# A change to a kernel

A Trainium2 kernel in raw Bass. Each change is traced through the code before it is run; then its result is given, and at the end why.

## The inputs

The reference program's inputs, by name, type and shape:

~~~text
L0_attn_x: float32 [8, 512, 512]
L0_attn_Wq: float32 [512, 2048]
L0_attn_Wk: float32 [512, 2048]
L0_attn_Wv: float32 [512, 2048]
L0_attn_Wg: float32 [512, 48]
L0_attn_Wo: float32 [2048, 512]
L0_ffn_W_r: float32 [512, 1]
L0_ffn_b_r: float32 [1]
L0_ffn_W1: float32 [512, 2048]
L0_ffn_b1: float32 [2048]
L0_ffn_W2: float32 [2048, 512]
L0_ffn_b2: float32 [512]
L0_ffn_position_ids: int32 [4, 1024]
L0_ffn_cache_position: int32 [1024]
~~~

## The kernel

This version passes the check below. Parts that the changes do not touch are left out, as marked.

~~~python
import numpy as np
import concourse.bass as bass
from concourse import mybir
from concourse.alu_op_type import AluOpType as ALU
B, N, D = 8, 512, 512
H, HD = 16, 128
BS = 64
NB = N // BS
WIN = 64
DFF = 4 * 512
# ... lines 11 to 16 stand in the diff
FT = DFF // P
EARLY = 6
BASE = 10000.0
F32, F32R, BF16 = mybir.dt.float32, mybir.dt.float32r, mybir.dt.bfloat16
ACT = mybir.ActivationFunctionType
# ... lines 22 to 27 left out
def consts():
    half = HD // 2
    inv = (np.float32(1.0) / np.float32(BASE) ** (np.arange(half, dtype=np.float32) / np.float32(half))).astype(np.float32)
    th = (np.arange(N, dtype=np.float32)[:, None] * inv[None, :]).astype(np.float32)
    cos, sin = np.cos(th).T.astype(np.float32), np.sin(th).T.astype(np.float32)
    cosk = np.concatenate([cos, cos])
    sink = np.concatenate([-sin, sin])
    rope = np.stack([cosk, sink], 1)
    p = np.arange(P)
    ident = np.eye(P)
    causal = np.where(p[None, :] <= p[:, None], 0.0, -NEG)
    c = np.arange(P + WIN)
    window = np.where((c[None, :] <= p[:, None] + WIN) & (c[None, :] >= p[:, None]), 0.0, -NEG)
    q = p[:, None] + P * np.arange(T)[None, :]
    ends = (np.arange(NB) + 1) * BS - 1
    cmask = np.where(q[:, :, None] >= ends, 0.0, NEG)
    some = (q >= ends[0]) / BS
    before = np.where(p[:, None] < p[None, :], 1.0, 0.0)
# ... lines 46 to 52 stand in the diff
for _n, _w in (("ident", P), ("window", P + WIN), ("cmask", T * NB), ("some", T)):
    MISC[_n] = (_at, _at + _w)
    _at += _w
MISCW = _at
class Region:
    def __init__(self, nc, at):
        self.nc, self.at = nc, at
    def __call__(self, name, shape, dt=F32):
# ... lines 61 to 63 left out
        t = self.nc.alloc_sbuf_tensor_at(name, shape, dt, offset=self.at)
        self.at += -(-n // 32) * 32
        return t
def f32(ap):
    return ap.bitcast(F32)
def build(nc, x, wq, wk, wv, wg, wo, wr, br, w1, b1, w2, b2, rope_d, misc_d, late_d, out):
# ... lines 70 to 76 left out
    banks = [nc.alloc_psum_tensor(f"bank{i}", [P, 512], F32) for i in range(8)]
    o_dram = nc.dram_tensor("o_scratch", [H * B, P, N], F32, kind="Internal").ap()
    def m(name):
        a, b = MISC[name]
        return misc[:, a:b]
# ... lines 82 to 87 left out
    chunks = Chunks(nc, Region(nc, xt_at), wo, o_dram)
    attend(nc, phase, banks, m, gates, gates_full, xt_hi, xt_lo, weights, rope_d, misc_d, o_dram, gates_dram, chunks)
    project_and_route(nc, xt_at, chunks, banks, m, late_d, x, wr, br, w1, b1, w2, b2, out)
class Weights:
    def __init__(self, nc, r, wq, wk, wv):
        self.nc = nc
        self.at = r.at
# ... lines 95 to 105 left out
    def load(self, sp, p, k, s):
        sp.dma_start(self.raw[k][s][:], self.dram[k][:, :, bass.ds(p * (2 * HD) + s * HD, HD)]).then_inc(self.loaded[k][s], 16)
    def load_v(self, sp, p):
        if not (isinstance(p, int) and p == 0):
            sp.wait_ge(self.v_split, p * 2)
        sp.dma_start(self.v_raw[:], self.dram[2][:, :, bass.ds(p * (2 * HD), 2 * HD)]).then_inc(self.v_loaded, 16)
    def high(self, act, p, k, s):
        act.wait_ge(self.loaded[k][s], p * 16 + 16)
        self.nc.scalar.activation(self.hi[k][s][:], self.raw[k][s][:], ACT.Copy).then_inc(self.split[k][s], 1)
    def high_v(self, act, p):
        act.wait_ge(self.v_loaded, p * 16 + 16)
        self.nc.scalar.activation(self.v_hi[:], self.v_raw[:], ACT.Copy).then_inc(self.v_split, 1)
    def low(self, eng, ops, p, k, s):
        eng.wait_ge(self.split[k][s], p * 2 + 1)
        ops.tensor_tensor(self.lo[k][s][:], self.raw[k][s][:], f32(self.hi[k][s][:]), ALU.subtract).then_inc(self.split[k][s], 1)
    def low_v(self, eng, ops, p):
        eng.wait_ge(self.v_split, p * 2 + 1)
        ops.tensor_tensor(self.v_lo[:], self.v_raw[:], f32(self.v_hi[:]), ALU.subtract).then_inc(self.v_split, 1)
def normalise(nc, phase, banks, misc, m, gates, xt_hi, xt_lo, x, wg, misc_d, weights):
# ... lines 125 to 137 left out
    S = nc.alloc_semaphore
# ... lines 139 to 148 left out
    with nc.Block() as block:
# ... lines 150 to 165 left out
        def _(pool):
            g = nc.gpsimd
            def refine(i):
                pool.wait_ge(inverted, i + 1)
                g.tensor_tensor(yy[:, i], y[:, i], y[:, i], ALU.mult).then_inc(newton, 1)
                pool.wait_ge(newton, i * NN + 1)
                g.tensor_tensor(yy[:, i], yy[:, i], ve[:, i], ALU.mult).then_inc(newton, 1)
                pool.wait_ge(newton, i * NN + 2)
                g.tensor_scalar(yy[:, i], yy[:, i], -0.5, 1.5, ALU.mult, ALU.add).then_inc(newton, 1)
                pool.wait_ge(newton, i * NN + 3)
                g.tensor_tensor(y[:, i], yy[:, i], y[:, i], ALU.mult).then_inc(newton, 1)
                pool.wait_ge(newton, i * NN + 4)
                g.tensor_scalar(minus[:, i], y[:, i], -1.0, None, ALU.mult).then_inc(newton, 1)
                pool.wait_ge(newton, i * NN + 5)
                g.tensor_tensor(minus[:, i], minus[:, i], mv[:, i, :, 0], ALU.mult).then_inc(newton, 1)
# ... lines 181 to 184 left out
            g.tensor_tensor(wg_lo[:], wg_raw, f32(wg_hi[:]), ALU.subtract).then_inc(wg_split, 1)
# ... lines 186 to 191 left out
        def _(dve):
            v = nc.vector
            def measure(i):
# ... lines 195 to 204 left out
                v.tensor_scalar(ve[:, i], mv[:, i, :, 1], EPS, None, ALU.add).then_inc(ve_ready, 1)
# ... lines 206 to 208 left out
            def low(i):
                for c in range(C):
                    dve.wait_ge(xt_hi_ready, i * C + c + 1)
                    v.tensor_tensor(xt_lo[:, i, c, :], xbank(i, c)[:, :], f32(xt_hi[:, i, c, :]), ALU.subtract).then_inc(xt_lo_ready, 1)
# ... lines 213 to 224 left out
        def _(act):
# ... lines 226 to 233 left out
            def high(i):
                for c in range(C):
                    act.wait_ge(xt_transposed, i * C + c + 1)
                    nc.scalar.activation(xt_hi[:, i, c, :], xbank(i, c)[:, :], ACT.Copy).then_inc(xt_hi_ready, 1)
            def copy_gates(i):
# ... lines 239 to 241 left out
                nc.scalar.activation(ge[i % 2][:], banks[6][:, :], ACT.Copy).then_inc(g_copied, 1)
            def place_gates(i):
                act.wait_ge(g_turned, i + 1)
                turned = banks[7][:, :].rearrange("p (t q) -> p t q", t=T)[:, :, 0:3 * H].rearrange("p t (r g s) -> p s t r g", r=3, s=2)
                for s in range(2):
                    nc.scalar.activation(gates_v[:, i, s], turned[:, s], ACT.Copy).then_inc(g_placed, 1)
# ... lines 248 to 251 left out
            nc.scalar.activation(wg_hi[:], wg_raw, ACT.Copy).then_inc(wg_split, 1)
# ... lines 253 to 276 left out
                        last = nc.tensor.transpose(xbank(i, c)[:, t * P:(t + 1) * P], xin[i % NX][:, t, c * P:(c + 1) * P], m("ident"))
# ... lines 278 to 292 left out
                    last = nc.tensor.transpose(banks[7][:, t * P:(t + 1) * P], ge[i % 2][:, t * P:(t + 1) * P], m("ident"))
# ... lines 294 to 305 left out
def attend(nc, phase, banks, m, gates, gates_full, xt_hi, xt_lo, weights, rope_d, misc_d, o_dram, gates_dram, chunks):
# ... lines 307 to 330 left out
    S = nc.alloc_semaphore
# ... lines 332 to 374 left out
    with nc.Block() as block:
        @block.sync
        def _(sp):
# ... lines 378 to 381 left out
            def store(p, k, j):
                u = unit(p, k, j)
                if j < 3:
                    p, k = (p, k - 1) if not (isinstance(k, int) and k == 0) else (p - 1, 3)
                    j += 4
                j -= 3
                sp.wait_ge(out_evacuated, u - 1)
                sp.dma_start(o_dram[bass.ds(p * PAIR + k * 2 + (j % 2) * B + j // 2, 1)].rearrange("o p n -> p (o n)"), o_sb[:])\
                    .then_inc(out_slot_free, 16)
# ... lines 391 to 397 left out
            def body(p, k, j, project=True, output=True, gate=False, ahead=False, split=False):
                u = unit(p, k, j)
                if output:
                    store(p, k, j)
                if project:
                    swap(u, 0)
                if gate:
                    load_gates(p)
                if split is not False:
                    sp.wait_ge(projected[0], split * PAIR - 1 + j % 2)
                    weights.load(sp, split, 0, j % 2)
                if project:
                    if output:
                        sp.wait_ge(out_slot_free, (u - 2) * 16 + 16)
                    swap(u, 1)
                if split is not False:
                    sp.wait_ge(projected[1], split * PAIR - 1 + j % 2)
                    weights.load(sp, split, 1, j % 2)
                if ahead is not False:
                    weights.load_v(sp, ahead)
# ... lines 418 to 451 left out
        def _(pool):
# ... lines 453 to 460 left out
            def low(u, k):
                pool.wait_ge(hi_done[k], u + 1)
                nc.gpsimd.tensor_tensor(qk_lo[k][:], s_full[k][:], f32(qk_hi[k][:]), ALU.subtract).then_inc(lo_done[k], 1)
            def body(p, k, j, split=False):
                u = unit(p, k, j)
                turn(u, 0)
                turn(u, 1)
                low(u, 0)
                low(u, 1)
                if split is not False:
                    if j % 2:
                        weights.low_v(pool, nc.gpsimd, split)
                    weights.low(pool, nc.gpsimd, split, 1, j % 2)
# ... lines 474 to 490 left out
        def _(pe):
# ... lines 492 to 499 left out
            def project_values(b, s):
                for i in range(2):
                    out = banks[7][:, :].rearrange("p (a i d) -> p i a d", a=2, i=2)[:, i]
                    at = (2 * s + i) * P
# ... lines 504 to 510 left out
            def body(p, k, j, project=True, score=True, end=True):
                u = unit(p, k, j)
                begun = isinstance(u, int) and u == 0
# ... lines 514 to 536 left out
                if end:
# ... lines 538 to 540 left out
                    for g, js in enumerate(((0,), (1,), (2, 3))):
                        if project and g:
                            pe.wait_ge(evacuated[2 - g], u + 1)
                        at = 0
# ... lines 545 to 555 left out
                if end:
# ... lines 557 to 559 left out
                    for i in range(T):
# ... lines 561 to 564 left out
                        slot = value_slot((j - 2) % 4, i)
# ... lines 566 to 585 left out
        def _(act):
# ... lines 587 to 592 left out
            def high(u, k):
# ... lines 594 to 596 left out
                nc.scalar.activation(qk_hi[k][:], s_full[k][:], ACT.Copy).then_inc(hi_done[k], 1)
            def pt_high(u, g):
                w = (512, 384, 384)[g]
                act.wait_ge(pt_ready, (u - 2) * 3 + g + 1)
                nc.scalar.activation(pt_hi[:, PTOFF[g]:PTOFF[g] + w], banks[PT_BANK[g]][:, 0:w], ACT.Copy).then_inc(pt_hi_done, 1)
# ... lines 602 to 611 left out
            def output_out(u):
                act.wait_ge(out_ready, u - 2)
                act.wait_ge(out_slot_free, (u - 3) * 16 + 16)
                nc.scalar.activation(o_sb[:], banks[6][:, :], ACT.Copy).then_inc(out_evacuated, 1)
# ... lines 616 to 621 left out
            def values_high(u, j):
                act.wait_ge(projected[2], u)
                a, b = value_slots((j - 1) % 4)
                nc.scalar.activation(v_hi[:, a:b + 1:b - a].rearrange("p a i d -> p a (i d)"),
                                     banks[7][:, :].rearrange("p (a n) -> p a n", a=2), ACT.Copy).then_inc(v_hi_done, 1)
            def body(p, k, j, project=True, score=True, end=True, values=True, output=True, split=False):
                u = unit(p, k, j)
                if output:
                    output_out(u)
                if project:
                    evacuate(u, 0)
                if end:
                    mix_far(u - 2, 2)
                    mix_far(u - 2, 1)
                if values:
                    values_high(u, j)
                if project:
                    evacuate(u, 1)
                if end:
                    for g in range(3):
                        pt_high(u, g)
                if score:
                    exp_of_row(u, 3)
                    exp_of_window(u, 3)
                if project:
                    high(u, 0)
                if split is not False:
                    weights.high(act, split, 0, j % 2)
                if score:
                    exp_of_row(u, 2)
                    exp_of_window(u, 2)
                    exp_of_row(u, 1)
                    exp_of_window(u, 1)
                    act.wait_ge(cmp_step, (u - 1) * NC + 3)
                    nc.scalar.activation(sc, sc, ACT.Exp).then_inc(exp_cmp, 1)
                    exp_of_row(u, 0)
                    exp_of_window(u, 0)
                if project:
                    high(u, 1)
                if split is not False:
                    if j % 2:
                        act.wait_ge(projected[2], split * PAIR)
                        weights.high_v(act, split)
                    weights.high(act, split, 1, j % 2)
# ... lines 666 to 688 left out
        def _(dve):
            def read(v, t):
# ... lines 691 to 695 left out
                nc.vector.tensor_tensor_reduce(out=win[:, t, lo:], in0=n[:, k0:k1], in1=m("window")[:, lo:], scale=1.0, scalar=3e38,
                                               op0=ALU.add, op1=ALU.min, accum_out=shift2[:, t:t + 1]).then_inc(win_masked, 1)
                nc.vector.reduce_sum(sc[:, t, 0:nb], n[:, 0:nb * BS].rearrange("p (n s) -> p n s", s=BS), AX.X).then_inc(row_read, 1)
            def mask(v, t):
                block = banks[t][:, t * P:(t + 1) * P]
                dve.wait_ge(scores_ready, v * T + scored_at[t])
                nc.vector.tensor_tensor(block, block, causal[:], ALU.add).then_inc(causal_masked, 1)
            def pt_low(u, g):
                w = (512, 384, 384)[g]
                dve.wait_ge(pt_hi_done, (u - 2) * 3 + g + 1)
                nc.vector.tensor_tensor(pt_lo[:, PTOFF[g]:PTOFF[g] + w], banks[PT_BANK[g]][:, 0:w],
                                        f32(pt_hi[:, PTOFF[g]:PTOFF[g] + w]), ALU.subtract).then_inc(pt_lo_done, 1)
            def mix(t, part, to):
                b0, b1 = part
# ... lines 710 to 721 left out
            def mix_window(v, t):
                lo, k0, k1 = near(t)
                dve.wait_ge(near_mixed, v * T + mixed_at[t])
                nc.vector.scalar_tensor_tensor(out=probs[:, E1OFF[t] + k0:E1OFF[t] + k1], in0=win[:, t, lo:], scalar=coef[:, 2, t:t + 1],
                                               in1=banks[t][:, k0:k1], op0=ALU.mult, op1=ALU.add).then_inc(probs_ready, 1)
            def values_low(u, j):
                a, b = value_slots(j)
                dve.wait_ge(v_hi_done, u + 1)
                nc.vector.tensor_tensor(v_lo[:, a:b + 1:b - a].rearrange("p a i d -> p a (i d)"),
                                        banks[7][:, :].rearrange("p (a n) -> p a n", a=2),
                                        f32(v_hi[:, a:b + 1:b - a]).rearrange("p a i d -> p a (i d)"), ALU.subtract).then_inc(v_lo_done, 1)
            def body(p, k, j, project=True, score=True, end=True, split=False):
# ... lines 734 to 743 left out
                if score:
# ... lines 745 to 749 left out
                    nc.vector.scalar_tensor_tensor(out=sc, in0=sc, scalar=-1.0 / BS,
                                                   in1=m("cmask").rearrange("p (t n) -> p t n", n=NB),
                                                   op0=ALU.mult, op1=ALU.add).then_inc(cmp_step, 1)
# ... lines 753 to 755 left out
                    nc.vector.tensor_tensor(sc, sc, mc[:].rearrange("p (t o) -> p t o", o=1).to_broadcast([P, T, NB]),
                                            ALU.subtract).then_inc(cmp_step, 1)
# ... lines 758 to 764 left out
                    nc.vector.tensor_tensor(coef[:, 0:2], rc[:, 0:2], gate[:, 0:2], ALU.mult).then_inc(cmp_step, 1)
                    dve.wait_ge(cmp_step, v * NC + 6)
                    nc.vector.tensor_tensor(cb[:], sc, coef[:, 0, :].rearrange("p (t o) -> p t o", o=1).to_broadcast([P, T, NB]),
                                            ALU.mult).then_inc(cmp_step, 1)
# ... lines 769 to 773 left out
                    nc.vector.tensor_tensor(coef[:, 2], rc[:, 2], gate[:, 2], ALU.mult).then_inc(win_step, 1)
# ... lines 775 to 798 left out
            nc.vector.tensor_tensor(gc, gc, m("some").rearrange("p (a t) -> p a t", a=1).to_broadcast([P, U, T]),
                                    ALU.mult).then_inc(zeros_set, 1)
# ... lines 801 to 815 left out
class Chunks:
    def __init__(self, nc, r, wo, o_dram):
# ... lines 818 to 833 left out
        S = nc.alloc_semaphore
# ... lines 835 to 844 left out
    def high_first(self, act, k):
        act.wait_ge(self.raw_loaded[0], k * 16 + 16)
        self.nc.scalar.activation(self.wo_hi[:, k * self.G:(k + 1) * self.G, :], self.o_raw[0][:], ACT.Copy).then_inc(self.wo_hi_split, 1)
# ... lines 848 to 850 left out
        self.nc.scalar.activation(self.o_hi[k % 2][:], self.o_raw[1][:], ACT.Copy).then_inc(self.hi_split, 1)
    def low_wo(self, dve, k):
        dve.wait_ge(self.wo_hi_split, k + 1)
        self.nc.vector.tensor_tensor(self.wo_lo[:, k * self.G:(k + 1) * self.G, :], self.o_raw[0][:],
                                     f32(self.wo_hi[:, k * self.G:(k + 1) * self.G, :]), ALU.subtract).then_inc(self.wo_lo_split, 1)
    def low(self, pool, b, k, slot):
        pool.wait_ge(self.hi_split, b * self.K + k + 1)
        self.nc.gpsimd.tensor_tensor(self.o_lo[k % 2][:], self.o_raw[slot][:], f32(self.o_hi[k % 2][:]),
                                     ALU.subtract).then_inc(self.lo_split, 1)
def project_and_route(nc, at, chunks, banks, m, late_d, x, wr, br, w1, b1, w2, b2, out):
# ... lines 861 to 869 stand in the diff
    wo_lo_split = chunks.wo_lo_split
    xin = r("xin2", [P, T, D])
# ... lines 872 to 879 stand in the diff
    br_all = r("br_all", [P, 1])
    b2_all = r("b2_all", [P, D])
    stats, mv = r("stats2", [P, T, 6]), r("mv2", [P, T, 2])
    ve, sd, y, yy = (r(f"{k}_2", [P, T]) for k in ("ve", "sd", "y", "yy"))
    wraw, wcol, count, sel, unsel, selcum, slot_sb = (r(k, [P, T]) for k in ("wraw", "wcol", "count", "sel", "unsel", "selcum", "slot_sb"))
    wsel = r("wsel", [P, T])
    assert r.at <= nc.sbuf_usable_end, r.at
    S = nc.alloc_semaphore
    small_loaded = S("small_loaded")
# ... lines 889 to 900 stand in the diff
    def wait_used(eng):
        eng.wait_ge(chunk_used, B * K + 2)
    def wait_raw_free(eng):
        eng.wait_ge(lo_split, B * K - 1)
# ... lines 905 to 912 stand in the diff
        def _(sp):
            def load_o(b, k):
                sp.wait_ge(lo_split, b * K + k - 1)
                sp.dma_start(o_raw[k % 2][:], o_v[:, k * G:(k + 1) * G, bass.ds(b, 1), :].rearrange("p g o n -> p (g o) n"))\
                    .then_inc(raw_loaded[k % 2], 16)
            def load_x(b):
                sp.wait_ge(x1_ready, b * T + 1)
                sp.dma_start(xin[:], x[bass.ds(b, 1)].rearrange("o (t p) d -> p (o t) d", p=P)).then_inc(x_loaded, 16)
            def body(b, more):
                if more:
                    for k in range(1, K):
                        load_o(b + 1, k)
                        if k == 1:
                            load_x(b + 1)
                    if more != "next":
                        load_o(b + 2, 0)
                else:
# ... lines 930 to 936 stand in the diff
                    sp.dma_start(wr_all[:], wr.rearrange("d o -> o d").to_broadcast([P, D])).then_inc(small_loaded, 16)
                    sp.dma_start(late[:], late_d).then_inc(small_loaded, 16)
                    sp.dma_start(b2_all[:], b2.rearrange("(o d) -> o d", o=1).to_broadcast([P, D])).then_inc(small_loaded, 16)
                    sp.dma_start(br_all[:], br.rearrange("(o d) -> o d", o=1).to_broadcast([P, 1])).then_inc(small_loaded, 16)
# ... lines 941 to 947 left out
        def _(act):
            def high(b, k):
                act.wait_ge(raw_loaded[k % 2], b * 32 + (k // 2) * 16 + 48)
                act.wait_ge(chunk_used, b * K + k + 1)
                nc.scalar.activation(o_hi[k % 2][:], o_raw[k % 2][:], ACT.Copy).then_inc(hi_split, 1)
            def body(b, more):
                if more:
                    high(b + 1, 1)
                else:
                    first(0)
                act.wait_ge(step, b * NS + 9)
                nc.scalar.activation(sd[:], ve[:], ACT.Sqrt).then_inc(sd_ready, 1)
                if more:
                    high(b + 1, 2)
                    high(b + 1, 3)
                    if more == "next":
                        first(-1)
                    else:
                        high(b + 2, 0)
                else:
                    for f in range(1, EARLY):
                        first(f)
# ... lines 970 to 977 stand in the diff
            high(1, 0)
            batches(act, body)
            rest()
        @block.gpsimd
        def _(pool):
# ... lines 983 to 985 left out
            nc.gpsimd.memset(ve[:], 0.0).then_inc(base_stored, 16)
            for k in range(1, K):
                chunks.low(pool, 0, k, 1)
            with pool.Fori(0, B - 1) as b:
                for k in range(K):
                    chunks.low(pool, b + 1, k, k % 2)
# ... lines 992 to 996 left out
        def _(pe):
# ... lines 998 to 1015 left out
            def body(b, more):
                if more:
                    chunk(b + 1, 0)
                    chunk(b + 1, 1)
                else:
                    pe.wait_ge(x1_ready, B * T + 1)
                    first(0)
                    first(1)
                    first(2)
                pe.wait_ge(diag_ready, b * T + T)
                nc.tensor.matmul(banks[4 if more else 6][:, :], ones, diag[:], start=True, stop=True).then_inc(row_ready, 1)
                if more:
                    chunk(b + 1, 2)
                else:
                    first(3)
                    first(4)
                pe.wait_ge(sel_ready, b + 1)
                nc.tensor.matmul(banks[5 if more else 6][:, 0:T], before, sel[:], start=True, stop=False)
                nc.tensor.matmul(banks[5 if more else 6][:, 0:T], ones, selcum[:], start=False, stop=True).then_inc(slot_ready, 1)
                if more:
                    chunk(b + 1, 3, rows=range(0, T // 2))
                else:
                    first(5)
                pe.wait_ge(onehot_ready, b * T + T)
                for c in range(C):
                    for t in range(T):
                        last = nc.tensor.matmul(banks[6][:, c * P:(c + 1) * P], z2[:, t, c * P:(c + 1) * P], onehot[:, t, :],
# ... lines 1043 to 1050 stand in the diff
                chunk(0, k, first=True)
            first, rest = ex_tensor(pe)
            batches(pe, body)
            rest()
        @block.vector
        def _(dve):
            v = nc.vector
            def body(b, more):
                at = [0]
                def after():
                    dve.wait_ge(step, b * NS + at[0])
                def did(ins):
                    ins.then_inc(step, 1)
                    at[0] += 1
                dve.wait_ge(x_loaded, b * 16 + 16)
                dve.wait_ge(base_stored, b * 16 + 16)
                for t in range(T):
# ... lines 1068 to 1071 left out
                    v.tensor_tensor(x1[:, t], xin[:, t], banks[t][:, :], ALU.add).then_inc(x1_ready, 1)
# ... lines 1073 to 1088 left out
                did(v.tensor_tensor(yy[:], yy[:], ve[:], ALU.mult))
                after()
                did(v.tensor_scalar(yy[:], yy[:], -0.5, 1.5, ALU.mult, ALU.add))
                after()
                did(v.tensor_tensor(y[:], yy[:], y[:], ALU.mult))
                after()
                for t in range(T):
                    v.tensor_scalar(z2[:, t], x1[:, t], mv[:, t, 0:1], y[:, t:t + 1], ALU.subtract, ALU.mult).then_inc(z2_ready, 1)
                if not more:
                    first(1)
                dve.wait_ge(small_loaded, 64)
                for t in range(T):
                    dve.wait_ge(z2_ready, b * T + t + 1)
                    after()
                    did(v.tensor_tensor_reduce(out=junk[:], in0=z2[:, t], in1=wr_all[:], scale=1.0, scalar=0.0,
# ... lines 1104 to 1110 stand in the diff
                if not more:
                    first(2)
                dve.wait_ge(row_ready, b + 1)
                for t in range(T):
                    after()
                    did(v.tensor_scalar(junk[:], banks[4 if more else 6][:, :], wcol[:, t:t + 1], None, ALU.is_ge, ALU.add,
                                        accum_out=count[:, t:t + 1]))
                after()
                did(v.tensor_scalar(sel[:], count[:], float(KTOP), None, ALU.is_lt))
                after()
                did(v.tensor_copy(selcum[:, 1:2], sel[:, 0:1]))
                v.tensor_tensor(wsel[:], wcol[:], sel[:], ALU.mult)
                v.tensor_scalar(unsel[:], sel[:], -1.0, 1.0, ALU.mult, ALU.add).then_inc(step, 1)
                at[0] += 1
# ... lines 1125 to 1127 left out
                v.tensor_tensor(selcum[:, 3:4], selcum[:, 2:3], sel[:, 2:3], ALU.add).then_inc(sel_ready, 1)
                if not more:
                    first(3)
                for t in range(T):
                    v.scalar_tensor_tensor(out=x1[:, t], in0=z2[:, t], scalar=unsel[:, t:t + 1], in1=x1[:, t],
                                           op0=ALU.mult, op1=ALU.add).then_inc(x1_kept, 1)
# ... lines 1134 to 1136 left out
                did(v.tensor_copy(slot_sb[:], banks[5 if more else 6][:, 0:T]))
                after()
                for t in range(T):
                    v.tensor_scalar(onehot[:, t], slots, slot_sb[:, t:t + 1], sel[:, t:t + 1],
                                    ALU.is_equal, ALU.mult).then_inc(onehot_ready, 1)
                if not more:
                    first(5)
                for t in range(T):
                    dve.wait_ge(x1_kept, b * T + t + 1)
                    v.scalar_tensor_tensor(out=x1[:, t], in0=b2_all[:], scalar=wsel[:, t:t + 1], in1=x1[:, t],
                                           op0=ALU.mult, op1=ALU.add).then_inc(base_ready, 1)
                dve.wait_ge(zsel_hi_done, b + 1)
                v.tensor_tensor(zsel_lo[:, :, bass.ds(b * P, P)], banks[6][:, :].rearrange("p (c s) -> p c s", c=C),
# ... lines 1150 to 1162 stand in the diff
    NG = B // GB
    w1_raw, w2_raw = ([raw(f"{n}{s}", [P, 512]) for s in range(2)] for n in ("w1_raw", "w2_raw"))
    w1_hi, w1_lo, w2_hi, w2_lo = ([split(f"{n}{s}", [P, 512], F32R) for s in range(2)] for n in ("w1_hi", "w1_lo", "w2_hi", "w2_lo"))
    assert raw.at <= chunks.raw_at[1] and split.at <= chunks.split_at[1]
    b1_sb = tail("b1_sb", [P, FT])
# ... lines 1168 to 1176 stand in the diff
    S = nc.alloc_semaphore
    bias_loaded = S("bias_loaded")
    w_loaded = [S("w12_loaded0"), S("w12_loaded1")]
# ... lines 1180 to 1203 stand in the diff
                return
            load_ahead(pair, s, f)
        def load_ahead(pair, s, f):
            if not (isinstance(pair, int) and pair == 0):
                sp.wait_ge(w1_lo_done, pair * 2 + s - 1)
# ... lines 1209 to 1232 stand in the diff
                for s in range(2):
                    load_ahead(0, s, s)
                    if s == 0:
                        sp.dma_start(b1_sb[:], b1).then_inc(bias_loaded, 16)
            early(f, load)
        def rest():
            wait_used(sp)
# ... lines 1240 to 1258 stand in the diff
            for raw, hi, lo, hi_done, lo_done in ((w1_raw, w1_hi, w1_lo, w1_hi_done, w1_lo_done),
# ... lines 1260 to 1268 stand in the diff
            raw, hi, done = ((w1_raw, w1_hi, w1_hi_done), (w2_raw, w2_hi, w2_hi_done))[which]
            act.wait_ge(w_loaded[s], pair * 32 + 32)
# ... lines 1271 to 1277 stand in the diff
                high(0, *nxt)
            act.wait_ge(hid_ready, pair * 2 + s + 1)
# ... lines 1280 to 1298 stand in the diff
                high(0, 0, 0)
                high(1, 0, 0)
                act.wait_ge(bias_loaded, 16)
            else:
# ... lines 1303 to 1310 stand in the diff
            pe.wait_ge(w1_lo_done, pair * 2 + s + 1)
            k = 0
            for c in range(C):
                for w, z in ((w1_hi, zsel_hi), (w1_hi, zsel_lo), (w1_lo, zsel_hi)):
                    last = nc.tensor.matmul(banks[4 + s][:, :], w[s][:, c * P:(c + 1) * P], z[:, c, g * GB * P:(g + 1) * GB * P],
# ... lines 1316 to 1340 stand in the diff
            pe.wait_ge(hid_lo_done, pair * 2 + s + 1)
# ... lines 1342 to 1361 stand in the diff
                hidden(0, 0, 0)
            early(f, lambda *at: step(0, *at))
# ... lines 1364 to 1402 stand in the diff
        "L0_ffn_W1", "L0_ffn_b1", "L0_ffn_W2", "L0_ffn_b2"]
def given(inputs):
    a = {n: np.ascontiguousarray(inputs[n]) for n in _INS}
    a["L0_ffn_b1"] = np.ascontiguousarray(a["L0_ffn_b1"].reshape(FT, P).T)
    a["rope"], a["misc"], a["late"] = consts()
    return a
def kernel(**inputs):
# ... lines 1410 to 1413 left out
    for name, a in given(inputs).items():
        arrays[f"in_{name}"] = a
        args.append(nc.dram_tensor(f"in_{name}", a.shape, mybir.dt.from_np(a.dtype), kind="ExternalInput").ap())
    out = nc.dram_tensor("out", (B, N, D), F32, kind="ExternalOutput").ap()
# ... lines 1418 to 1420 left out
~~~

## The check

Each version is built for the chip and then run in the instruction-level simulator with its race detector on. The run must end, and the outputs must be finite and agree with the reference within bounds. A version can fail by a data race, a semaphore race, a deadlock, NaN or inf, wrong values, a read of memory that it has not written, or a refusal by the build. The simulator fills memory that was never written with NaN and refuses most reads of bytes that still belong to an earlier tile.

## Change 1, to the kernel above

~~~diff
--- before.py
+++ after.py
@@ -11,6 +11,7 @@
 KTOP = int(0.125 * 1024)
 EPS = 1e-5
 NEG = -1e30
+FAR = 8192
 P = 128
 T = N // P
 C = D // P
@@ -46,7 +47,7 @@
     slot = np.broadcast_to(p[None, :], (P, P))
     ones = np.ones((P, P))
     misc = np.concatenate([x.reshape(P, -1) for x in (ident, window, cmask, some, causal)], 1)
-    late = np.concatenate([before, slot, ones], 1)
+    late = np.concatenate([before, slot, ones, p[:, None] - FAR], 1)
     return rope.reshape(P, -1).astype(np.float32), misc.astype(np.float32), late.astype(np.float32)
 MISC = {}
 _at = 0
@@ -861,9 +862,8 @@
     r = Region(nc, chunks.end)
     zsel_hi = r("zsel_hi", [P, C, B * P], F32R)
     zsel_lo = r("zsel_lo", [P, C, B * P], F32R)
-    place = r("place", [P, B, N], F32R)
-    weight = r("weight", [P, B, T])
-    base_dram = nc.dram_tensor("base_scratch", [B, P, T, D], F32, kind="Internal").ap()
+    info = r("info", [P, B, 2])
+    tags = r("tags", [P, T, 2])
     G, K, wo_hi, wo_lo = chunks.G, chunks.K, chunks.wo_hi, chunks.wo_lo
     o_raw, o_hi, o_lo, o_v = chunks.o_raw, chunks.o_hi, chunks.o_lo, chunks.o_v
     raw_loaded, hi_split, lo_split, chunk_used = chunks.raw_loaded, chunks.hi_split, chunks.lo_split, chunks.chunk_used
@@ -872,8 +872,9 @@
     x1 = r("x1", [P, T, D])
     z2 = r("z2", [P, T, D])
     wr_all = r("wr_all", [P, D])
-    late = r("late", [P, 3 * P])
+    late = r("late", [P, 3 * P + 1])
     before, slots, ones = (late[:, k * P:(k + 1) * P] for k in range(3))
+    number = late[:, 3 * P:3 * P + 1]
     junk = r("junk", [P, D])
     diag = r("diag", [P, N])
     onehot = r("onehot", [P, T, P])
@@ -889,12 +890,13 @@
     x_loaded, acc_ready, x1_ready = S("x2_loaded"), S("acc_ready"), S("x1_ready")
     step, sd_ready, z2_ready = S("route_step"), S("sd2_ready"), S("z2_ready")
     diag_ready, row_ready, sel_ready, slot_ready = S("diag_ready"), S("row_ready"), S("sel_ready"), S("slot_ready")
-    onehot_ready, zsel_ready, place_ready = S("onehot_ready"), S("zsel_ready"), S("place_ready")
-    zsel_hi_done, zsel_lo_done, place_done = S("zsel_hi_done"), S("zsel_lo_done"), S("place_done")
+    onehot_ready, zsel_ready, info_ready = S("onehot_ready"), S("zsel_ready"), S("info_ready")
+    zsel_hi_done, zsel_lo_done, info_done = S("zsel_hi_done"), S("zsel_lo_done"), S("info_done")
+    tags_set = S("tags_set")
     x1_kept, base_ready, base_stored = S("x1_kept"), S("base_ready"), S("base_stored")
     NS = 4 + 4 + 1 + 5 + T + 1 + 1 + T + 1 + 3 + 1
     def batches(eng, body):
-        with eng.Fori(0, B - 2) as b:
+        for b in range(B - 2):
             body(b, True)
         body(B - 2, "next")
         body(B - 1, False)
@@ -905,8 +907,8 @@
     def wait_split_free(eng):
         eng.wait_ge(chunk_used, B * K + 1)
     ex_sync, ex_gpsimd, ex_scalar, ex_tensor, ex_vector = experts(
-        nc, at, chunks, r, banks, zsel_hi, zsel_lo, place, weight, base_dram,
-        (wait_used, wait_raw_free, wait_split_free, zsel_lo_done, place_done, base_stored), w1, b1, w2, b2, out)
+        nc, at, chunks, r, banks, zsel_hi, zsel_lo, info,
+        (wait_used, wait_raw_free, wait_split_free, zsel_lo_done, info_done, base_stored), w1, b1, w2, b2, out)
     assert r.at <= nc.sbuf_usable_end, r.at
     with nc.Block() as block:
         @block.sync
@@ -930,7 +932,7 @@
                     for f in range(EARLY + 2):
                         first(f)
                 sp.wait_ge(base_ready, b * T + T)
-                sp.dma_start(base_dram[bass.ds(b, 1)].rearrange("o p t d -> p (o t) d"), x1[:]).then_inc(base_stored, 16)
+                sp.dma_start(out[b].rearrange("(t p) d -> p t d", p=P), x1[:]).then_inc(base_stored, 16)
             for k in range(1, K):
                 chunks.load_first(sp, k)
                 if k == 1:
@@ -970,8 +972,8 @@
                 act.wait_ge(zsel_ready, b + 1)
                 nc.scalar.activation(zsel_hi[:, :, bass.ds(b * P, P)], banks[6][:, :].rearrange("p (c s) -> p c s", c=C),
                                      ACT.Copy).then_inc(zsel_hi_done, 1)
-                act.wait_ge(place_ready, b + 1)
-                nc.scalar.activation(place[:, bass.ds(b, 1), :], banks[7][:, :], ACT.Copy).then_inc(place_done, 1)
+                act.wait_ge(info_ready, b + 1)
+                nc.scalar.activation(info[:, b, :], banks[7][:, 0:2], ACT.Copy).then_inc(info_done, 1)
             for k in range(1, K):
                 chunks.high_first(act, k)
             first, rest = ex_scalar(act)
@@ -1043,8 +1045,8 @@
                                                 start=(t == 0), stop=(t == T - 1))
                 last.then_inc(zsel_ready, 1)
                 for t in range(T):
-                    last = nc.tensor.transpose(banks[7][:, t * P:(t + 1) * P], onehot[:, t, :], m("ident"))
-                last.then_inc(place_ready, 1)
+                    last = nc.tensor.matmul(banks[7][:, 0:2], onehot[:, t, :], tags[:, t, :], start=(t == 0), stop=(t == T - 1))
+                last.then_inc(info_ready, 1)
                 if more:
                     chunk(b + 1, 3, rows=range(T // 2, T))
             for k in range(K):
@@ -1104,7 +1106,11 @@
                                                op0=ALU.mult, op1=ALU.add, accum_out=wraw[:, t:t + 1]))
                 after()
                 did(v.tensor_scalar(wcol[:], wraw[:], br_all[:, 0:1], None, ALU.add))
-                did(v.tensor_scalar(weight[:, bass.ds(b, 1), :], wraw[:].rearrange("p (o t) -> p o t", o=1), br_all[:, 0:1], None, ALU.add))
+                if b:
+                    dve.wait_ge(info_done, b)
+                else:
+                    dve.wait_ge(tags_set, 1 + T)
+                did(v.tensor_scalar(tags[:, :, 1], wraw[:], br_all[:, 0:1], None, ALU.add))
                 after()
                 for t in range(T):
                     v.tensor_scalar(diag[:, t * P:(t + 1) * P], m("ident"), wcol[:, t:t + 1], None, ALU.mult).then_inc(diag_ready, 1)
@@ -1150,13 +1156,18 @@
                                 f32(zsel_hi[:, :, bass.ds(b * P, P)]), ALU.subtract).then_inc(zsel_lo_done, 1)
                 assert at[0] == NS, (at[0], NS)
             v.memset(selcum[:], 0.0)
+            v.memset(tags[:], 0.0).then_inc(tags_set, 1)
+            dve.wait_ge(tags_set, 1)
+            dve.wait_ge(small_loaded, 64)
+            for t in range(T):
+                v.tensor_scalar(tags[:, t, 0:1], number, float(t * P), None, ALU.add).then_inc(tags_set, 1)
             for k in range(1, K):
                 chunks.low_wo(dve, k)
             first, rest = ex_vector(dve)
             batches(dve, body)
             rest()
-def experts(nc, at, chunks, tail, banks, zsel_hi, zsel_lo, place, weight, base_dram, routed, w1, b1, w2, b2, out):
-    wait_used, wait_raw_free, wait_split_free, zsel_lo_done, place_done, base_stored = routed
+def experts(nc, at, chunks, tail, banks, zsel_hi, zsel_lo, info, routed, w1, b1, w2, b2, out):
+    wait_used, wait_raw_free, wait_split_free, zsel_lo_done, info_done, base_stored = routed
     r = Region(nc, at)
     raw, split, apart = Region(nc, chunks.raw_at[0]), Region(nc, chunks.split_at[0]), Region(nc, chunks.raw_at[1])
     GB = 4
@@ -1168,9 +1179,10 @@
     hid = [r(f"hid{s}", [P, GB * P]) for s in range(2)]
     hid_hi = [r(f"hid_hi{s}", [P, GB * P], F32R) for s in range(2)]
     hid_lo = [apart(f"hid_lo{s}", [P, GB * P], F32R) for s in range(2)]
-    ff_hi, ff_lo = r("ff_hi", [P, GB, D], F32R), r("ff_lo", [P, GB, D], F32R)
-    NBASE = 4
-    base = [r(f"base{s}", [P, T, D]) for s in range(NBASE)]
+    rows = r("rows", [P, B, D])
+    away = tail("away", [P, B])
+    row_at = tail("row_at", [P, B], mybir.dt.int32)
+    out_rows = out.rearrange("b n d -> (b n) d")
     assert r.at <= chunks.raw_at[0] and apart.at <= chunks.split_at[0]
     w1_v = w1.rearrange("(c p) f -> p c f", p=P)
     w2_v = w2.rearrange("(f p) d -> f p d", p=P)
@@ -1180,24 +1192,12 @@
     w1_hi_done, w1_lo_done, w2_hi_done, w2_lo_done = S("w1_hi_done"), S("w1_lo_done"), S("w2_hi_done"), S("w2_lo_done")
     hid_ready, gelu_done, hid_hi_done, hid_lo_done = S("hid_ready"), S("gelu_done"), S("hid_hi_done"), S("hid_lo_done")
     step_done, ffacc_ready = S("step_done"), S("ffacc_ready")
-    ff_hi_done, ff_lo_done = S("ff_hi_done"), S("ff_lo_done")
-    spread_ready, final_ready = S("spread_ready"), S("final_ready")
-    base_loaded = [S(f"base_loaded{s}") for s in range(NBASE)]
-    stored = [S(f"stored{s}") for s in range(NBASE)]
-    def spread_bank(n):
-        return 6 + n % 2 if n < GB * T else 4 + n % T
+    rows_cleared, at_step, rows_loaded, final_ready, rows_stored = S("rows_cleared"), S("at_step"), S("rows_loaded"), S("final_ready"), S("rows_stored")
     def early(f, body):
         body(f // 2, f % 2, f, f == 0, False)
     def tiles(eng, g, body, begun=EARLY):
-        if g:
-            for f in range(FT):
-                body(g * FT // 2 + f // 2, f % 2, f, f == 0, f == FT - 1)
-            return
-        with eng.Fori(begun // 2, FT // 2 - 1) as pair:
-            for s in range(2):
-                body(pair, s, pair * 2 + s, False, False)
-        for s in range(2):
-            body(FT // 2 - 1, s, FT - 2 + s, False, s == 1)
+        for f in range(0 if g else begun, FT):
+            body(g * FT // 2 + f // 2, f % 2, f, f == 0, f == FT - 1)
     def sync(sp):
         def load(pair, s, f, first, last):
             if isinstance(pair, int) and pair % (FT // 2) == 0:
@@ -1209,24 +1209,6 @@
                 sp.wait_ge(w2_lo_done, pair * 2 + s - 1)
             sp.dma_start(w1_raw[s][:].rearrange("p (c f) -> p c f", c=C), w1_v[:, :, bass.ds(f * P, P)]).then_inc(w_loaded[s], 16)
             sp.dma_start(w2_raw[s][:], w2_v[bass.ds(f, 1)].rearrange("o p d -> p (o d)")).then_inc(w_loaded[s], 16)
-        def load_base(n):
-            b, t = divmod(n, T)
-            if b >= NBASE and t == 0:
-                sp.wait_ge(stored[b % NBASE], 16 * T * (b // NBASE))
-            if t == 0:
-                sp.wait_ge(base_stored, 16 * (b + 2))
-            sp.dma_start(base[b % NBASE][:, t], base_dram[b, :, t]).then_inc(base_loaded[b % NBASE], 16)
-        def store(n):
-            b, t = divmod(n, T)
-            sp.wait_ge(final_ready, n + 1)
-            sp.dma_start(out[b, t * P:(t + 1) * P, :], base[b % NBASE][:, t]).then_inc(stored[b % NBASE], 16)
-        def load_and_store(pair, s, f, first, last):
-            load(pair, s, f, first, last)
-            if f >= 3:
-                store(f - 3)
-            for n in [f + T] if f < FT // 2 else [2 * f - FT // 2 + T, 2 * f - FT // 2 + T + 1]:
-                if n < (B - 2) * T:
-                    load_base(n)
         def first(f):
             if f == 0:
                 wait_raw_free(sp)
@@ -1240,19 +1222,9 @@
             tiles(sp, 0, load, begun=EARLY + 2)
             for s in range(2):
                 load_ahead(FT // 2, s, s)
-            for n in range(T):
-                load_base(n)
-            tiles(sp, 1, load_and_store)
-            for n in range((B - 2) * T, (B - 1) * T):
-                load_base(n)
-            for n in range(FT - 3, FT):
-                store(n)
-            for n in range((B - 1) * T, B * T):
-                load_base(n)
-            for n in range(FT, B * T):
-                store(n)
-            for s in range(NBASE):
-                sp.wait_ge(stored[s], 16 * T * (B // NBASE))
+            tiles(sp, 1, load)
+            sp.wait_ge(base_stored, 16 * (B + 1))
+            sp.wait_ge(rows_stored, 16 * B)
         return first, rest
     def gpsimd(pool):
         def low(pair, s, f, first, last):
@@ -1260,9 +1232,32 @@
                                                   (w2_raw, w2_hi, w2_lo, w2_hi_done, w2_lo_done)):
                 pool.wait_ge(hi_done, pair * 2 + s + 1)
                 nc.gpsimd.tensor_tensor(lo[s][:], raw[s][:], f32(hi[s][:]), ALU.subtract).then_inc(lo_done, 1)
+        def fetch(b):
+            pool.wait_ge(info_done, b + 1)
+            nc.gpsimd.tensor_scalar(away[:, b:b + 1], info[:, b, 0:1], float(FAR + b * N), None, ALU.add).then_inc(at_step, 1)
+            pool.wait_ge(at_step, 2 * b + 1)
+            nc.gpsimd.tensor_copy(row_at[:, b:b + 1], away[:, b:b + 1]).then_inc(at_step, 1)
+            pool.wait_ge(at_step, 2 * b + 2)
+            pool.wait_ge(rows_cleared, 1)
+            pool.wait_ge(base_stored, 16 * (b + 2))
+            nc.gpsimd.indirect_dma_start(rows[:, b, :], None, out_rows, bass.IndirectOffsetOnAxis(ap=row_at[:, b:b + 1], axis=0),
+                                         bounds_check=B * N - 1, oob_is_err=False).then_inc(rows_loaded, 16)
+        def put_back(b):
+            pool.wait_ge(final_ready, b + 1)
+            nc.gpsimd.indirect_dma_start(out_rows, bass.IndirectOffsetOnAxis(ap=row_at[:, b:b + 1], axis=0), rows[:, b, :], None,
+                                         bounds_check=B * N - 1, oob_is_err=False).then_inc(rows_stored, 16)
+        def low_and_rows(pair, s, f, first, last):
+            low(pair, s, f, first, last)
+            g = pair // (FT // 2)
+            if 8 <= f < 8 + GB:
+                fetch(g * GB + f - 8)
+            if g and 2 <= f < 2 + GB:
+                put_back(f - 2)
         def rest():
             for g in range(NG):
-                tiles(pool, g, low)
+                tiles(pool, g, low_and_rows)
+            for q in range(GB):
+                put_back(GB + q)
         return lambda f: early(f, low), rest
     def scalar(act):
         def high(which, pair, s):
@@ -1271,7 +1266,7 @@
             if not (isinstance(pair, int) and pair == 0):
                 act.wait_ge((hid_ready, step_done)[which], pair * 2 + s - 1)
             nc.scalar.activation(hi[s][:], raw[s][:], ACT.Copy).then_inc(done, 1)
-        def body(pair, s, f, first, last, rows=None):
+        def body(pair, s, f, first, last):
             nxt = (pair + s, 1 - s)
             end = last and pair == B * P * FT // (GB * P) // 2 - 1
             if not end:
@@ -1280,19 +1275,8 @@
             nc.scalar.activation(hid[s][:], banks[4 + s][:, :], ACT.Gelu_apprx_tanh, bias=b1_sb[:, bass.ds(f, 1)]).then_inc(gelu_done, 1)
             act.wait_ge(gelu_done, pair * 2 + s + 1)
             nc.scalar.activation(hid_hi[s][:], hid[s][:], ACT.Copy).then_inc(hid_hi_done, 1)
-            if first and rows is not None:
-                split_rows(rows)
             if not end:
                 high(1, *nxt)
-        def split_rows(g):
-            for q in range(GB):
-                if q < GB - 1:
-                    act.wait_ge(ffacc_ready, g * (GB - 1) + q + 1)
-                else:
-                    act.wait_ge(step_done, FT if g < NG - 1 else NG * FT - 1)
-                nc.scalar.activation(ff_hi[:, q], banks[q][:, :], ACT.Copy).then_inc(ff_hi_done, 1)
-        def body_and_rows(pair, s, f, first, last):
-            body(pair, s, f, first, last, rows=0)
         def first(f):
             if f < 0:
                 wait_split_free(act)
@@ -1303,8 +1287,7 @@
                 early(f, body)
         def rest():
             tiles(act, 0, body)
-            tiles(act, 1, body_and_rows)
-            split_rows(1)
+            tiles(act, 1, body)
         return first, rest
     def tensor(pe):
         def hidden(g, pair, s):
@@ -1316,25 +1299,12 @@
                                             start=(k == 0), stop=(k == 3 * C - 1))
                     k += 1
             last.then_inc(hid_ready, 1)
-        def spread(b, t):
-            n = b * T + t
-            pe.wait_ge(ff_lo_done, b + 1)
-            if n >= 2:
-                pe.wait_ge(final_ready, n - (T - 1) if n >= GB * T + T else min(n - 1, GB * T))
-            for k, v in enumerate((ff_hi, ff_lo)):
-                last = nc.tensor.matmul(banks[spread_bank(n)][:, :], place[:, b, t * P:(t + 1) * P], v[:, b % GB],
-                                        start=(k == 0), stop=(k == 1))
-            last.then_inc(spread_ready, 1)
         def step(g, pair, s, f, first, last):
             if not last:
                 hidden(g, pair + s, 1 - s)
             elif g + 1 < NG:
                 pe.wait_ge(zsel_lo_done, B)
-                pe.wait_ge(place_done, B)
                 hidden(g + 1, pair + s, 1 - s)
-            if g:
-                for n in range(f - 1 if f else 0, f + 1 if last else f):
-                    spread((g - 1) * GB + n // T, n % T)
             if g == NG - 1 and isinstance(f, int) and f == FT - 2:
                 return
             pe.wait_ge(w2_lo_done, pair * 2 + s + 1)
@@ -1342,20 +1312,14 @@
             both = g == NG - 1 and last
             for q in range(GB):
                 if g and first:
-                    pe.wait_ge(ff_lo_done, (g - 1) * GB + q + 1)
+                    pe.wait_ge(final_ready, (g - 1) * GB + q + 1)
                 for i in ((0, 1) if both else (s,)):
                     for k, (h, w) in enumerate(((hid_hi, w2_hi), (hid_hi, w2_lo), (hid_lo, w2_hi))):
                         ins = nc.tensor.matmul(banks[q][:, :], h[i][:, q * P:(q + 1) * P], w[i][:],
                                                start=(first and k == 0), stop=(last and i == s and k == 2))
                 if last and q < GB - 1:
                     ins.then_inc(ffacc_ready, 1)
-                if both and q:
-                    if q == GB - 1:
-                        ins.then_inc(step_done, 1)
-                    for t in range(T):
-                        spread(g * GB + q - 1, t)
-            if not both:
-                ins.then_inc(step_done, 1)
+            ins.then_inc(step_done, 1)
         def first(f):
             if f == 0:
                 pe.wait_ge(zsel_lo_done, GB)
@@ -1364,39 +1328,32 @@
         def rest():
             tiles(pe, 0, lambda *at: step(0, *at))
             tiles(pe, 1, lambda *at: step(1, *at))
-            for t in range(T):
-                spread(B - 1, t)
         return first, rest
     def vector(dve):
         def low(pair, s, f, first, last):
             dve.wait_ge(hid_hi_done, pair * 2 + s + 1)
             nc.vector.tensor_tensor(hid_lo[s][:], hid[s][:], f32(hid_hi[s][:]), ALU.subtract).then_inc(hid_lo_done, 1)
-        def low_rows(g, q):
-            dve.wait_ge(ff_hi_done, g * GB + q + 1)
-            nc.vector.tensor_tensor(ff_lo[:, q], banks[q][:, :], f32(ff_hi[:, q]), ALU.subtract).then_inc(ff_lo_done, 1)
-        def final(b, t):
-            n = b * T + t
-            if t == 0:
-                dve.wait_ge(base_loaded[b % NBASE], 16 * T * (b // NBASE + 1))
-            dve.wait_ge(spread_ready, n + 1)
-            nc.vector.scalar_tensor_tensor(out=base[b % NBASE][:, t], in0=banks[spread_bank(n)][:, :], scalar=weight[:, b, t:t + 1],
-                                           in1=base[b % NBASE][:, t], op0=ALU.mult, op1=ALU.add).then_inc(final_ready, 1)
+        def final(b):
+            g, q = divmod(b, GB)
+            dve.wait_ge(rows_loaded, 16 * (b + 1))
+            if q < GB - 1:
+                dve.wait_ge(ffacc_ready, g * (GB - 1) + q + 1)
+            else:
+                dve.wait_ge(step_done, FT if g < NG - 1 else NG * FT - 1)
+            nc.vector.scalar_tensor_tensor(out=rows[:, b, :], in0=banks[q][:, :], scalar=info[:, b, 1:2], in1=rows[:, b, :],
+                                           op0=ALU.mult, op1=ALU.add).then_inc(final_ready, 1)
         def low_and_final(pair, s, f, first, last):
             low(pair, s, f, first, last)
             if first:
                 for q in range(GB):
-                    low_rows(0, q)
-            for n in range(f - 1 if f else 0, f + 1 if last else f):
-                final(n // T, n % T)
+                    final(q)
         def rest():
+            wait_used(dve)
+            nc.vector.memset(rows[:], 0.0).then_inc(rows_cleared, 1)
             tiles(dve, 0, low)
             tiles(dve, 1, low_and_final)
-            low_rows(1, 0)
             for q in range(GB):
-                if q + 1 < GB:
-                    low_rows(1, q + 1)
-                for t in range(T):
-                    final(GB + q, t)
+                final(GB + q)
         return lambda f: early(f, low), rest
     return sync, gpsimd, scalar, tensor, vector
 _INS = ["L0_attn_x", "L0_attn_Wq", "L0_attn_Wk", "L0_attn_Wv", "L0_attn_Wg", "L0_attn_Wo", "L0_ffn_W_r", "L0_ffn_b_r",
~~~

### Trace

1. The hunks in order.
- Constants: `FAR = 8192`; `late` gains a column `p - FAR`, so it is [128, 385].
- `place`, `weight` and `base_dram` go; `info` [P, 8, 2] and `tags` [P, 4, 2] come in. `number` is column 384 of `late`.
- Semaphores `place_*` become `info_*`, and `tags_set` is new. `batches` is unrolled in Python.
- SP stores `x1` into `out[b]` and increments `base_stored` by 16.
- ACT copies `banks[7][:, 0:2]` to `info[:, b, :]`. PE replaces four transposes by a four-matmul group in bank 7.
- DVE writes `tags[:, :, 1]` per batch and `tags[:, t, 0]` once.
- Experts: `ff_hi`, `ff_lo`, `base` and the spread path go. `rows` [P, 8, 512], `away`, `row_at`, `fetch`, `put_back`, `final(b)` and the semaphores `rows_cleared`, `at_step`, `rows_loaded`, `rows_stored` come in. `tiles` is unrolled.

2. Setup of `tags`. The memset increments `tags_set` to 1, DVE waits for 1, then waits `small_loaded` 64, and four column writes bring it to 5. Batch 0 waits `1 + T` = 5. Could the early `small_loaded` wait block SP? SP issues those four loads in its `k == 1` branch, right after `chunks.load_first(sp, 1)`. The waits inside `load_first` are left out. The DVE loop starts at k = 1, so chunk 0 is split before this block. Nothing printed makes `load_first(sp, 1)` depend on `low_wo(dve, 1)`, so no cycle is visible.

3. Reuse of `tags`. For b = 1, DVE waits `info_done` 1 before overwriting column 1. That increment comes from the ACT copy, which waited `info_ready` 1, which the last tag matmul of batch 0 raises. The write-after-read closes. In the other direction PE waits `onehot_ready` b*T+T, and DVE issued the onehot instructions after an `after()` that covers the counted `tags` write. The `did` count is unchanged, one for one, so `NS` holds. Bank 7 closes by the same chain: batch b+1's onehot follows DVE's `info_done` wait.

4. Values. The group computes `onehot.T @ tags`, so slot s receives (n - 8192, weight) for its token. Selection is count < 128 with the token itself counted, so without ties 127 tokens are chosen and a slot stays empty. What happens to that slot? Its info is (0, 0), so `away` = 8192 + 512b. That is above `B * N - 1` = 4095, and the DMA drops it. For a chosen token, `away` = n + 512b, between 0 and 4095. All values are integers below 2^24, so the int32 copy is exact. The empty slot's row in `rows` holds the memset zero, and its update is finite times 0. No NaN arises.

5. The base store. `out[b]` viewed as p t d matches the `(t p)` layout in which `xin` was loaded. `base_stored` starts with 16 from the Pool memset. DVE's body waits b*16+16, so each store is issued only after the previous one is complete. A wait for 16(b+2) therefore means exactly batches 0 to b.

6. Space. In region `r`, 16 KiB of `rows` replaces 16 KiB of ff buffers and 32 KiB of `base`. The tail loses the 16 KiB `place` and gains little. `rows` overlays chunk storage, and `wait_used(dve)` precedes its memset, as `wait_used(sp)` precedes SP's remaining work. Both asserts are easier than before.

7. Expert counts. Group 0 runs f = 6..15 after the early six, with pair = f // 2. Group 1 runs f = 0..15 with pair 8..15. `step_done` rises once per step except at f = 14 of group 1, to a total of 31. `final(3)` waits 16 and `final(7)` waits 31; both agree. `ffacc_ready` rises three per group, and the waits are 1..3 and 4..6. PE's first step of group 1 waits `final_ready` q+1 before overwriting bank q. DVE reaches `final(q)` after `low` for hidden 16, which needs only PE's earlier hidden and ACT. Could Pool close a cycle? It issues `fetch(0..3)` at f = 8..11 of group 0, before any `put_back`. No cycle.

8. Gather operands. `rows[:, b, :]` is [128, 512], with offsets [128, 1] int32 on axis 0 of `out_rows` [4096, 512]. GpSimd issues it, as the skill's DMA page requires for indirect transfers. `at_step` orders tensor_scalar, then tensor_copy, then DMA: 2b+1, 2b+2. `rows_cleared` orders the memset before the gather. No GpSimd operand lies in PSUM.

9. The rows of `out`. `fetch(4)` can be issued while `put_back(3)` is in flight. Do the bytes meet? Batch b touches rows 512b..512b+511 only, and slots within a batch are distinct. The real addresses are disjoint. Whether the detector takes the whole of `out_rows` for an indirect transfer cannot be read from the code, so this stays a risk and not a finding.

10. Completion of the gathers. `fetch(b)` ends with `.then_inc(rows_loaded, 16)` on one semaphore for all eight batches. Pool issues fetch 0, 1, 2, 3 at f = 8, 9, 10, 11. Between them it waits `w1_hi_done`/`w2_hi_done`, `info_done`, `at_step`, `rows_cleared` and `base_stored`. None of these depends on `rows_loaded`. So all four gathers may be in flight at once. DVE then runs `dve.wait_ge(rows_loaded, 16 * (b + 1))`: 16 for `final(0)`, 32, 48, 64. Can 16 be reached without fetch 0 being complete? The Trainium skill's DMA page, under why a DMA increments its semaphore by 16, says each of up to 16 engines posts its own +1, and that two in-flight DMAs sharing one semaphore let the later one's early increments fill the earlier one's count. It asks for one semaphore per in-flight slot. So 16 may be, for example, 12 from fetch 0 and 4 from fetch 1.

11. Does something else close it? `final(0)` also waits `ffacc_ready` 1, raised by PE at f = 15 of group 0. PE got there through `w2_lo_done`, which Pool raises after issuing the fetches. That orders the issue of the gathers, not their completion. Same-queue issue does not help, as the skill's page says two DMAs through one engine are not ordered. The wait for 64 is exact: `fetch(4)` comes after `put_back(3)`, which waits `final_ready` 4. The waits 16, 32 and 48 are not exact. Group 1 repeats this with 80, 96 and 112; 128 is exact.

12. Comparison with the other DMA semaphores. `w_loaded[s]` waits the full sum of both loads, and the next load on s waits until they are consumed. `rows_stored` is waited only at its total, 128. `base_stored` is serial (step 5). `rows_loaded` is the only changed one waited at a partial total with later, unordered increments outstanding.

13. Weighing. The semaphore ambiguity exists on every schedule as an ordering fact, although the gathers normally land long before DVE reads them, so the values would come out right. It is met at `final(0)`. The whole-tensor view of `out` ranks second and depends on the detector. Routing, values, space and deadlock all close. The forecast is a semaphore race on `rows_loaded`, with a pass possible if the detector takes one Pool queue's completions as ordered.

Verdict before the run: it fails with a semaphore race (chance of passing: 36 in 100).

### Result

The version failed with a semaphore race.

~~~text
SemaphoreRace: DVE (I-37582) waits for semaphore $222 rows_loaded >= 16, which can be met by Pool (I-33831) (incremented it to 16) and also by Pool (I-33873) (incremented it to 64): on hardware the wait may pass after either.
~~~

## Trying a fix

Steps 10 and 11 found this fault: `rows_loaded` serves gathers 0 to 3 in flight together. DVE's wait is for 16 in `final(0)`; Pool's named gathers raise it to 16 and to 64. A repair can give each simultaneous gather of a group its own semaphore.

~~~diff
--- before.py
+++ after.py
@@ -1193,5 +1193,6 @@
     hid_ready, gelu_done, hid_hi_done, hid_lo_done = S("hid_ready"), S("gelu_done"), S("hid_hi_done"), S("hid_lo_done")
     step_done, ffacc_ready = S("step_done"), S("ffacc_ready")
-    rows_cleared, at_step, rows_loaded, final_ready, rows_stored = S("rows_cleared"), S("at_step"), S("rows_loaded"), S("final_ready"), S("rows_stored")
+    rows_cleared, at_step, final_ready, rows_stored = S("rows_cleared"), S("at_step"), S("final_ready"), S("rows_stored")
+    rows_loaded = [S(f"rows_loaded{q}") for q in range(GB)]
     def early(f, body):
         body(f // 2, f % 2, f, f == 0, False)
@@ -1242,5 +1243,5 @@
             pool.wait_ge(base_stored, 16 * (b + 2))
             nc.gpsimd.indirect_dma_start(rows[:, b, :], None, out_rows, bass.IndirectOffsetOnAxis(ap=row_at[:, b:b + 1], axis=0),
-                                         bounds_check=B * N - 1, oob_is_err=False).then_inc(rows_loaded, 16)
+                                         bounds_check=B * N - 1, oob_is_err=False).then_inc(rows_loaded[b % GB], 16)
         def put_back(b):
             pool.wait_ge(final_ready, b + 1)
@@ -1336,5 +1337,5 @@
         def final(b):
             g, q = divmod(b, GB)
-            dve.wait_ge(rows_loaded, 16 * (b + 1))
+            dve.wait_ge(rows_loaded[q], 16 * (g + 1))
             if q < GB - 1:
                 dve.wait_ge(ffacc_ready, g * (GB - 1) + q + 1)
~~~

Each semaphore now has at most one gather in flight. `fetch(4 + q)` adds its second 16 only after `put_back(q)` has waited `final_ready` q+1, hence after DVE's wait for 16; the wait for 32 is the full total. Three more semaphores replace a larger number that the change removed. The remaining risk is step 9's: a detector that takes all of `out_rows` for an indirect transfer could now report a data race on `out`. Chance of passing: 77 in 100.

The patched version passed the check.

The run confirms that a semaphore per slot `q` removes the race and that the step 9 risk raises no report here; the patched version was not run on a chip. It is a cure: DVE's waits for 16 and 32 each need the right gather to have landed. No wait was added, so the four gathers of a group may still overlap and the change is kept whole. A semaphore for each gather was not the only repair: on the one semaphore, waits for the group totals, 64 in group 0 and 128 in group 1, would also have been exact, but each `final` would then wait for all four gathers of its group. The other printed DMA waits show no such slip.

## Why change 1 failed

A partial count tells which transfers have landed only if every later increment is ordered after the wait or after the increments that the wait counts. `base_stored` keeps to this, since each store is issued only after the previous one has landed; for the wait for 16, gathers 1 to 3 are ordered after neither. The Trainium skill's DMA page gives the rule: one semaphore for each in-flight slot. Before the change, `base_loaded` had one per slot, waited at the full `16 * T` of a batch's loads, and a reload waited `stored`. By that page a chip could be harmed too: DVE could update `rows[:, b, :]` before its gather lands.

The trace in hindsight. Step 10 decided it, and step 11 rightly separated issue from completion and exact totals from partial ones. The result settles step 13's doubt: one Pool queue's completions do not count as ordered. A DMA's packets may be spread over several engines, which finish independently. Step 13's remark that the gathers normally land early was not measured. The risk of step 9 was overlap on `out_rows`; the patched version keeps those accesses and no race was reported. Step 2 rested partly on the left-out body of `load_first`; the patched version, with the same lines, ends.

To carry over. When a change adds several DMAs that increment one semaphore, check for each wait below the total whether some later DMA's increments are ordered neither after the wait nor after the increments that the wait counts; if so, the count does not say which transfer landed.
